# A change to a kernel

A Trainium2 kernel in raw Bass. Each change is traced through the code before it is run; then its result is given, and at the end why.

## The inputs

From the reference program:

~~~python
kernel_name = 'mk_macaron_d1_jaxref_r4_429858'
_drawn_inputs = setup_inputs
def setup_inputs(seed: int=0):
    np.random.seed(seed)
    _w = jnp.asarray
    def _L0_attn_setup():
        import jax, jax.numpy as jnp
        import numpy as np
        def _sin_rpe(Lq, d_model, dtype):
            inv_freq = 1.0 / 10000.0 ** (jnp.arange(0, d_model, 2, dtype=jnp.float32) / d_model)
            pos = jnp.arange(-(Lq - 1), Lq, dtype=jnp.float32)
            ang = pos[:, None] * inv_freq[None, :]
            emb = jnp.zeros((2 * Lq - 1, d_model), dtype=jnp.float32)
            emb = emb.at[:, 0::2].set(jnp.sin(ang)).at[:, 1::2].set(jnp.cos(ang))
            return emb.astype(dtype)
        def _rel_shift(x):
            B, H, Lq, Lr = x.shape
            xp = jnp.concatenate([jnp.zeros((B, H, Lq, 1), x.dtype), x], axis=-1)
            xp = xp.reshape(B, H, Lr + 1, Lq)
            return xp[:, :, 1:].reshape(B, H, Lq, Lr)[..., Lr - Lq:]
        key = jax.random.key(seed)
        ks = jax.random.split(key, 7)
        B, Lq, D, H = (1, 512, 256, 16)
        d_head = D // H
        s = 0.02
        return {'w': jax.random.normal(ks[0], (B, Lq, D), jnp.float32), 'Wq': jax.random.normal(ks[1], (D, D), jnp.float32) * s, 'Wk': jax.random.normal(ks[2], (D, D), jnp.float32) * s, 'Wv': jax.random.normal(ks[3], (D, D), jnp.float32) * s, 'Wr': jax.random.normal(ks[4], (D, D), jnp.float32) * s, 'u_bias': jax.random.normal(ks[5], (H, d_head), jnp.float32) * 0.02, 'v_bias': jax.random.normal(ks[6], (H, d_head), jnp.float32) * 0.02}
    _L0_attn_in = _L0_attn_setup()
    def _L0_ffn_setup():
        import jax, jax.numpy as jnp
        import numpy as np
        TOP_K = 2
        key = jax.random.key(seed)
        k1, k2, k3, k4 = jax.random.split(key, 4)
        B_, S, D = (4, 2048, 256)
        E, R = (8, 16)
        x = jax.random.normal(k1, (B_, S, D), dtype=jnp.float32)
        Wg = jax.random.normal(k2, (D, E), dtype=jnp.float32) * 0.02
        A = jax.random.normal(k3, (E, D, R), dtype=jnp.float32) * 0.02
        Bm = jax.random.normal(k4, (E, R, D), dtype=jnp.float32) * 0.02
        return {'x': x, 'Wg': Wg, 'A': A, 'B': Bm}
    _L0_ffn_in = _L0_ffn_setup()
    _d = {'L0_attn_w': _L0_attn_in['w'], 'L0_attn_Wq': _L0_attn_in['Wq'], 'L0_attn_Wk': _L0_attn_in['Wk'], 'L0_attn_Wv': _L0_attn_in['Wv'], 'L0_attn_Wr': _L0_attn_in['Wr'], 'L0_attn_u_bias': _L0_attn_in['u_bias'], 'L0_attn_v_bias': _L0_attn_in['v_bias'], 'L0_ffn_Wg': _L0_ffn_in['Wg'], 'L0_ffn_A': _L0_ffn_in['A'], 'L0_ffn_B': _L0_ffn_in['B']}
    _x0 = _d['L0_attn_w']
    _d['L0_attn_w'] = jax.random.normal(jax.random.fold_in(jax.random.key(seed), 1), (2, 2048, 256), dtype=_x0.dtype)
    del _x0
    return _d
def setup_inputs(seed=0):
    import zlib
    import numpy as np
    out = dict(_drawn_inputs(seed))
    spreads = {}
    factors = {'L0_attn_Wq': 8.0,
     'L0_attn_Wk': 8.0,
     'L0_attn_Wv': 7.583,
     'L0_attn_Wr': 8.0,
     'L0_attn_u_bias': 8.0,
     'L0_attn_v_bias': 8.0,
     'L0_ffn_Wg': 3.617,
     'L0_ffn_A': 3.114,
     'L0_ffn_B': 3.123}
    for name, (base, spread) in spreads.items():
        noise = np.random.default_rng([zlib.crc32(name.encode()), seed]).standard_normal(out[name].shape)
        drawn = base * np.exp(spread * noise) if base else spread * noise
        out[name] = jnp.asarray(drawn.astype(out[name].dtype))
    for name, factor in factors.items():
        out[name] = (out[name] * factor).astype(out[name].dtype)
    return out
~~~

## The kernel

This version passes the check below. Parts that the changes do not touch are left out, as marked.

~~~python
from contextlib import ExitStack
import concourse.bass as bass
from concourse import mybir
ALU = mybir.AluOpType
ACT = mybir.ActivationFunctionType
AX = mybir.AxisListType
F32 = mybir.dt.float32
BF16 = mybir.dt.bfloat16
U32 = mybir.dt.uint32
P = 128
Q_PARTS = (0, 0, 0, 1, 1, 2)
EPS = 1e-5
def build_program(nc, x, wq_t, wk_t, wv_t, wr_t, u_bias, bias_blocks, w_in, w_out, pos_t, ident, fold, iota, out):
    NB, L, D = x.shape
    E = iota.shape[2]
    ER = w_out.shape[0]
    R = ER // E
    H, DH = 16, D // 16
    KT = D // P
    NI = L // P
    NPOS = 2 * L
    WIN = L + P
    TG = 4
    GT = TG * P
    GB = L // GT
    NG = NB * GB
    HEADS = NB * H
    STACK = len(Q_PARTS) * DH
    VW = DH + 1
    SCALE = float(DH) ** -0.5
    NEG = -3.0e38
    BANK = 512
    assert (P, D, DH, KT, ER) == (128, 256, 16, 2, 128)
    ctx = ExitStack()
    with ctx:
        def sb(name, shape, dt=F32):
            return ctx.enter_context(nc.sbuf_tensor(name, shape, dt))
        def sem(name):
            return ctx.enter_context(nc.semaphore(name))
        def banks(c, tag):
            return [c.enter_context(nc.psum_tensor(f"bank{i}_{tag}", [P, BANK], F32)) for i in range(8)]
        qu_parts = nc.dram_tensor("qu_parts", (3, HEADS * DH, L), BF16, kind="Internal").ap()
        k_parts = nc.dram_tensor("k_parts", (3, HEADS * DH, L), BF16, kind="Internal").ap()
        pos_parts = nc.dram_tensor("pos_parts", (3, H * DH, NPOS), BF16, kind="Internal").ap()
        pos_bias_parts = nc.dram_tensor("pos_bias_parts", (3, H, NPOS), BF16, kind="Internal").ap()
        v_heads = nc.dram_tensor("v_heads", (HEADS, P, NI * VW), F32, kind="Internal").ap()
        x_one = nc.dram_tensor("x_one", (NB, L, D), F32, kind="Internal").ap()
        attended = nc.dram_tensor("attended", (HEADS, P, NI * DH), F32, kind="Internal").ap()
# ... lines 49 to 52 left out
        def token_tiles(ap):
            return ap.rearrange("b (n p) d -> p (b n) d", p=P)
        def by_head(ap):
            return ap.rearrange("p (h d) -> p h d", h=H)
        NORM_STEPS = 2 * TG + 1
        FFN_STEPS = NORM_STEPS + 3 * TG + 7
        LANES = 2
        NPAIR = GB // LANES
        def in_step(*lanes):
            while lanes:
                lanes = [lane for lane in lanes if next(lane, "ended") != "ended"]
        def two_banks(bank, lane):
            return bank[2 * lane:2 * lane + 2] * 2
        def ffn_buffers(c, banks_of_lane, tag):
            def s(name, shape, dt=F32):
                return c.enter_context(nc.sbuf_tensor(f"{name}_{tag}", shape, dt))
            return dict(
                bank=banks_of_lane,
                norm=s("normed", [P, TG, D]), norm_t=s("normed_t", [P, KT, GT]),
                stats=s("stats", [P, TG, 6]), mean_var=s("mean_var", [P, TG, 2]), rstd=s("rstd", [P, TG]),
                var=s("var", [P, TG]), root=s("root", [P, TG]),
                logits=s("logits", [P, TG, E]), top=s("top", [P, TG, 8]), top_i=s("top_i", [P, TG, 8], U32),
                top_f=s("top_f", [P, TG, 2]), diff=s("diff", [P, TG]), ex=s("ex", [P, TG]),
                den=s("den", [P, TG]), w=s("w_top", [P, 2, TG]), mask=s("mask", [P, 2, TG, E]),
                gate=s("gate", [P, TG, E]), hw=s("hw", [P, TG, ER]), hw_t=s("hw_t", [P, GT]))
        def ffn_sems(tag):
            names = ("var", "rooted", "normed", "norm_tp", "norm_t", "hidden", "diff", "exp", "gated", "gated_tp", "gated_t",
                     "ffn", "chain", "y")
            return {n: sem(f"{n}_{tag}") for n in names}
        def wait_apart(eng, semaphore, count):
            eng.wait_ge(semaphore, count)
            eng.nop(nofuse=True)
# ... lines 85 to 102 left out
        def pairs(one_bank, width):
            return one_bank[:, 0:2 * width].rearrange("p (t c) -> p t c", t=2)
        def root(act, B, S, no):
            act.wait_ge(S["var"], no)
            act.activation(B["root"][:, :], B["var"][:, :], ACT.Sqrt).then_inc(S["rooted"], 1)
# ... lines 108 to 167 left out
        def ffn_act(act, B, S, g, no):
            root(act, B, S, no)
            yield
            for kt in range(KT):
                act.wait_ge(S["norm_tp"], g * KT + (kt + 1))
                act.copy(B["norm_t"][:, kt, :], B["bank"][kt][:, :]).then_inc(S["norm_t"], 1)
            yield
            act.wait_ge(S["diff"], g + 1)
            act.activation(B["ex"][:, :], B["diff"][:, :], ACT.Exp).then_inc(S["exp"], 1)
            yield
            act.wait_ge(S["gated_tp"], g + 1)
            act.copy(B["hw_t"][:, :], B["bank"][0][:, :]).then_inc(S["gated_t"], 1)
        def transpose_normed(pe, B, transposed):
            for kt in range(KT):
                for t in range(TG):
                    last = pe.matmul(B["bank"][kt][:, t * P:(t + 1) * P], lhsT=B["norm"][:, t, kt * P:(kt + 1) * P],
                                     rhs=ident_sb[:, :], is_transpose=True, start=True, stop=True)
                last.then_inc(transposed, 1)
# ... lines 186 to 208 left out
        FT, RING = 4, 6
        GQ = FT * P
        QW = GQ + 16
        RUNS = ((0, 3), (3, 2), (5, 1))
        NLOAD = 16 * len(RUNS)
        def first_of_head(name, shape, dt=BF16):
            return ctx.enter_context(nc.sbuf_tensor(name, shape, dt))
# ... lines 216 to 224 left out
        def load_same(sp, dst, src, row, lo, n, loaded):
            for first, count in RUNS:
                part = Q_PARTS[first]
                sp.dma_start(dst[first * DH:(first + count) * DH, 0:n],
                             src[part:part + 1, bass.ds(row, DH), lo:lo + n].rearrange("s r n -> r s n")
                             .to_broadcast([DH, count, n]))\
                    .then_inc(loaded, 16)
        def load_apart(sp, dst, src, row, n, loaded, runs):
            for first, count in runs:
                sp.dma_start(dst[first * DH:(first + count) * DH, 0:n],
                             src[0:count, bass.ds(row, DH), 0:n].rearrange("s r n -> r s n")).then_inc(loaded, 16)
        def load_head_bias(sp, dst, head, loaded):
            sp.dma_start(dst[STACK:STACK + 3, :].rearrange("s (o n) -> s o n", o=1),
                         pos_bias_parts[:, bass.ds(head, 1), :]).then_inc(loaded, 16)
        def load_values(sp, dst, head, loaded):
            sp.dma_start(dst[:, :, :].rearrange("p t w -> p (t w)"),
                         v_heads[bass.ds(head, 1), :, :].rearrange("o p n -> p (o n)")).then_inc(loaded, 16)
        with ExitStack() as c1:
            def s1(name, shape, dt=F32):
                return c1.enter_context(nc.sbuf_tensor(name, shape, dt))
# ... lines 245 to 248 left out
            QB = 32
            blocks_sb = s1("blocks_sb", [P, 2, KT, QB])
            pos_sb = s1("pos_sb", [P, 2, KT, BANK])
            NPJ = 2 * KT
            NSPLIT = 2 * KT
            NPC = NPOS // BANK
            PER_BANK = P // QB
            ROUNDS = NG // LANES
            bank = banks(c1, "one")
            LB, LS = [], []
# ... lines 259 to 280 left out
            def chunks_in(slot):
                return len(range(slot, NPC, NSPLIT)) + (PER_BANK if slot == NPC % NSPLIT else 0)
            SPLIT_AT = 6
            SPLITS = list(range(SPLIT_AT, SPLIT_AT + NSPLIT))
            SLOTS = 18
            POS_SLOTS = (0, 0, 0, 0, 4, 8, 11, 14, 17)
            def pos_bank(m):
                return bank[4 + m]
            def bias_bank(lane):
                return bank[6 + lane]
            def by_round(first, first_slots, second, second_slots, positions):
                for i in range(ROUNDS + 1):
# ... lines 293 to 295 left out
                    for slot in range(SLOTS):
                        if i == 0:
                            for c, at in enumerate(POS_SLOTS):
                                if at == slot:
                                    positions(c)
                        for slots, lane in both:
                            if slot in slots:
                                next(lane, "ended")
            def batch_and_group(lane, i):
                return i // NPAIR, i % NPAIR * LANES + lane
            @block.sync
            def _(sp):
                def load_pos(c):
                    sp.dma_start(pos_sb[:, c % 2],
                                 pos_t[:, c * BANK:(c + 1) * BANK].rearrange("(k p) n -> p k n", p=P))\
                        .then_inc(pos_loaded[c % 2], 16)
                def store_pos(c):
                    for m, (B, S) in enumerate(zip(LB, LS)):
                        sp.wait_ge(S["part3"], c + 1)
                        sp.dma_start(pos_parts[:, m * P:(m + 1) * P, c * BANK:(c + 1) * BANK].rearrange("s r n -> r s n"),
                                     B["part"][:, c % NSPLIT]).then_inc(S["stored"][c % NSPLIT], 16)
                def store_pos_bias():
                    for lane, (B, S) in enumerate(zip(LB, LS)):
                        sp.wait_ge(S["part3"], NPC + 1)
                        for i in range(PER_BANK):
                            first = (lane * PER_BANK + i) * BANK
                            sp.dma_start(pos_bias_parts[:, :, first:first + BANK].rearrange("s h n -> h s n"),
                                         B["part"][i * QB:i * QB + H, NPC % NSPLIT])\
                                .then_inc(S["stored"][NPC % NSPLIT], 16)
# ... lines 325 to 335 left out
                def load_x(b):
                    sp.dma_start(x_all[:, b * NI:(b + 1) * NI, :], x[b].rearrange("(n p) d -> p n d", p=P))\
                      .then_inc(x_loaded[b], 16)
# ... lines 339 to 341 left out
                def positions(c):
                    if 1 < c < NPC:
                        for S in LS:
                            sp.wait_ge(S["projected"], c - 1)
                        load_pos(c)
                    if c < NB:
                        load_x(c)
                    if c:
                        store_pos(c - 1)
                    if c == NPC:
                        store_pos_bias()
                def store_values(B, S, i, b, q):
                    sp.wait_ge(S["v_out"], (i + 1) * TG)
                    sp.dma_start(v_heads[b * H:(b + 1) * H, :, q * (TG * VW):(q + 1) * (TG * VW)]
                                 .rearrange("h p n -> p h n"),
                                 B["v"][:, :, :, :].rearrange("p h t w -> p h (t w)")).then_inc(S["v_stored"], 16)
                def first(lane, i):
                    B, S = LB[lane], LS[lane]
                    b, q = batch_and_group(lane, i)
                    sp.wait_ge(S["y"], (i + 1) * TG)
                    sp.dma_start(token_tiles(x_one)[:, (b * GB + q) * TG:(b * GB + q + 1) * TG, :],
                                 B["x_one"][i % 2][:, :, :]).then_inc(S["x_one_stored"], 16)
                    yield
                def second(lane, i):
                    B, S = LB[lane], LS[lane]
                    b, q = batch_and_group(lane, i)
                    if lane == 0 and i == ROUNDS - 1:
                        load_first_head()
                    for j in range(NSPLIT):
                        if j == KT and i == ROUNDS - 1:
                            store_values(B, S, i, b, q)
                        if lane == LANES - 1 and i == ROUNDS - 1:
                            sp.wait_ge(part3_last, j + 1)
                        else:
# ... lines 376 to 383 left out
                def load_first_head():
# ... lines 385 to 388 left out
                    sp.wait_ge(q_padded, 2 * RING)
                    load_apart(sp, pos[0], pos_parts, 0, NPOS, head_pos_loaded[0], RUNS)
                    load_head_bias(sp, pos[0], 0, head_pos_loaded[0])
                    load_same(sp, q[0], qu_parts, 0, 0, QW, q_loaded[0])
                    load_apart(sp, ks[0], k_parts, 0, L, ks_loaded[0], RUNS)
                    for j in range(1, FT):
                        load_same(sp, q[j], qu_parts, 0, j * GQ, GQ if j == FT - 1 else QW, q_loaded[j])
# ... lines 396 to 403 left out
            def _(pe):
                def project_bias(c):
                    lane, i = c // PER_BANK, c % PER_BANK
                    for m, (B, S) in enumerate(zip(LB, LS)):
                        pe.wait_ge(S["proj_out"], c + 1)
                        last = pe.matmul(bias_bank(lane)[i * QB:(i + 1) * QB, :], lhsT=blocks_sb[:, 1, m, :],
                                         rhs=B["proj"][:, c % NPJ, :], start=(m == 0), stop=(m == KT - 1))
                    last.then_inc(biased, 1)
# ... lines 412 to 427 left out
                def first(lane, i):
                    B, S = LB[lane], LS[lane]
                    if i:
                        pe.wait_ge(S["y"], i * TG)
                    yield from ffn_pe(pe, B, S, i, w_in_sb, w_out_sb)
                def second(lane, i):
                    B, S = LB[lane]["second"], LS[lane]
# ... lines 435 to 465 left out
            def _(act):
# ... lines 467 to 485 left out
                def first(lane, i):
                    yield from ffn_act(act, LB[lane], LS[lane], i, i + 1)
                def second(lane, i):
                    B, S = LB[lane], LS[lane]
# ... lines 490 to 496 left out
                    def project_out(j):
                        act.wait_ge(S["projected"], i * NPJ + (NPC + j + 1))
                        act.copy(B["proj"][:, j, :], two["bank"][j % 2][:, :]).then_inc(S["proj_out"], 1)
                    def part_1(j):
                        act.wait_ge(S["proj_out"], i * NPJ + (NPC + j + 1))
                        act.wait_ge(S["stored"][j], 16 * (i + 1 + chunks_in(j)))
                        act.activation(B["part"][:, j, 0, :], B["proj"][:, j, :], ACT.Identity,
                                       scale=1.0 if j < KT else -1.0, bias=bias_sb[:, j:j + 1] if j < KT else 0.0)\
                            .then_inc(S["part1"], 1)
# ... lines 506 to 520 left out
                    yield
                    for t in range(TG):
                        act.wait_ge(S["v_projected"], 2 * i + (t // 2 + 1))
                        if t == 0:
                            act.wait_ge(S["v_stored"], 16 * (i + 1))
                        act.copy(B["v"][:, :, t, 0:DH], by_head(pairs(two["bank"][t // 2], D)[:, t % 2, :]))\
                           .then_inc(S["v_out"], 1)
                by_round(first, [1, 4, 8, 15], second, [1, 4, 5] + SPLITS + [SPLIT_AT + NSPLIT], positions)
            @block.vector
            def _(dve):
                def rest_1(B, S, number, slot, p, by, op):
                    dve.wait_ge(S["part1"], number + 1)
                    whole = B["proj"][:, p, :] if p is not None else bias_bank(LS.index(S))[:, :]
                    dve.scalar_tensor_tensor(B["rest"][:, slot, :], whole, by, B["part"][:, slot, 0, :],
                                             op, ALU.subtract).then_inc(S["rest1"], 1)
                for i in range(RING):
                    dve.memset(q[i][0:STACK, GQ:QW], 0.0).then_inc(q_padded, 1)
                    dve.memset(q[i][STACK:STACK + 3, :], 1.0).then_inc(q_padded, 1)
                dve.wait_ge(w_loaded, 16 * 11)
                dve.tensor_tensor(blocks_sb[:, 1, :, :], blocks_sb[:, 1, :, :], blocks_sb[:, 0, :, :], ALU.subtract)\
                   .then_inc(blocks_ready, 1)
                def positions(c):
                    for B, S in zip(LB, LS):
                        if c >= NSPLIT:
                            dve.wait_ge(S["part3"], c - NSPLIT + 1)
                        rest_1(B, S, c, c % NSPLIT, c % NPJ if c < NPC else None, -1.0, ALU.mult)
                def first(lane, i):
                    B, S = LB[lane], LS[lane]
                    b, q = batch_and_group(lane, i)
                    dve.wait_ge(x_loaded[b], 16)
                    yield from ffn_dve(dve, B, S, i, i * FFN_STEPS, i + 1,
                                       lambda t: by_head(x_all[:, b * NI + q * TG + t, :]),
                                       lambda t: by_head(B["x_one"][i % 2][:, t, :]), S["x_one_stored"])
                def second(lane, i):
                    B, S = LB[lane], LS[lane]
                    wait_apart(dve, S["y"], (i + 1) * TG)
                    yield from layer_norm(dve, B["second"], S["second"], i * NORM_STEPS, i + 1,
                                          lambda t: by_head(B["x_one"][i % 2][:, t, :]), S["normed2"])
                    yield
                    for j in range(NSPLIT):
                        dve.wait_ge(S["part3"], i * NSPLIT + (NPC + 1 + j - (NSPLIT - 1)) if i else NPC + 1)
                        rest_1(B, S, i * NSPLIT + (NPC + 1 + j), j, j,
                               bias_sb[:, j:j + 1] if j < KT else -1.0, ALU.add if j < KT else ALU.mult)
                        if lane == LANES - 1 and i == ROUNDS - 1:
                            dve.wait_ge(S["rest1"], i * NSPLIT + (NPC + 1 + j + 1))
                            dve.tensor_copy(B["part"][:, j, 1, :], B["rest"][:, j, :]).then_inc(part2_last, 1)
                            dve.wait_ge(part2_last, j + 1)
                            dve.tensor_tensor(B["part"][:, j, 2, :], B["rest"][:, j, :], B["part"][:, j, 1, :],
                                              ALU.subtract).then_inc(part3_last, 1)
                        yield
                by_round(first, list(range(4)) + list(range(5, 15)) + [SLOTS - 1], second, list(range(4)) + SPLITS,
                         positions)
            @block.gpsimd
            def _(pool):
                for B, S in zip(LB, LS):
                    pool.memset(B["v"][:, :, :, DH:VW], 1.0).then_inc(S["v_padded"], 1)
                def parts_2_and_3(B, S, number, slot):
                    wait_apart(pool, S["rest1"], number + 1)
                    pool.tensor_copy(B["part"][:, slot, 1, :], B["rest"][:, slot, :]).then_inc(S["part2"], 1)
                    pool.wait_ge(S["part2"], number + 1)
                    pool.tensor_tensor(B["part"][:, slot, 2, :], B["rest"][:, slot, :], B["part"][:, slot, 1, :],
                                       ALU.subtract).then_inc(S["part3"], 1)
                for c in range(NPC + 1):
                    for B, S in zip(LB, LS):
                        parts_2_and_3(B, S, c, c % NSPLIT)
                for i in range(ROUNDS):
                    for j in range(NSPLIT):
                        for B, S in zip(LB, LS[:-1] if i == ROUNDS - 1 else LS):
                            parts_2_and_3(B, S, i * NSPLIT + (NPC + 1 + j), j)
        QUAD, SRC = 32, 2
        MWIN = L + QUAD
        to_move = sb("to_move", [P, SRC * FT, MWIN])
        to_move_runs = to_move[:, :, :].rearrange("p t w -> p (t w)")
        x_again = to_move_runs[:, 0:NB * NI * D].rearrange("p (n d) -> p n d", d=D)
        attended_sb = to_move_runs[:, NB * NI * D:2 * NB * NI * D].rearrange("p (h t d) -> p h t d", h=HEADS, t=NI)
        x_again_loaded = [sem(f"x_one_loaded{b}") for b in range(NB)]
        assert 2 * NB * NI * D <= SRC * FT * MWIN and HEADS * NI * DH == NB * NI * D
        with ExitStack() as c2:
            def s2(name, shape, dt=F32):
                return c2.enter_context(nc.sbuf_tensor(name, shape, dt))
            def ps2(name, width):
                return c2.enter_context(nc.psum_tensor(name, [P, width], F32))
            CLUSTER = 4
            MOVE_ORDER = [CLUSTER * c + i for i in range(CLUSTER) for c in range(QUAD // CLUSTER)]
            DST, HALVES = 3, 2
            NK, NH = L // BANK, 2
            HALF = L // NH
            TILES, GROUPS = HEADS * NI, HEADS * NI // FT
            ITEMS = FT * NK + 1
            NT = 12 * NI
            FIRST, STEPS = 4, 2
            PAIR = NB * NI
            POS_AHEAD, AC_AHEAD = 11, 2
            PSL = 4
            assert FIRST + STEPS * NT < TILES - 3 * NI // 2 and NT % (FT * DST) == 0 and NT % (FT * RING) == 0 and NT % (2 * PAIR) == 0
            low = s2("low", [P, 16, NH])
            score = s2("score", [P, DST * FT, MWIN])
            ks.append(s2("ks1", [STACK, L], BF16))
            pos.append(s2("pos1", [STACK + 3, NPOS], BF16))
            vs.append(s2("vs1", [P, NI, VW]))
            prob_t = s2("prob_t", [P, PSL, BANK])
            acc_sb = s2("acc_sb", [P, FT * P])
            rden = s2("rden", [P, FT])
            head_out = s2("head_out", [P, 2, NI, DH])
            POS = [ps2(f"pos_bank{i}", BANK) for i in range(3)]
            AC = ps2("ac_bank", HALF)
            PT = [ps2(f"pt_bank{i}", BANK) for i in range(2)]
            ACC = ps2("acc_bank", FT * P)
            pos_loaded = head_pos_loaded
            output_stored = [sem(f"output_stored{u}") for u in range(2)]
            moved = [sem(f"moved{i}") for i in range(DST)]
            acc_zeroed = sem("acc_zeroed")
            pos_full, pos_out = sem("pos_full"), sem("pos_out")
            ac_full, added, exped = sem("ac_full"), sem("added"), sem("exped")
            turned, weighed = sem("turned"), sem("weighed")
            copied, copied_act = sem("copied"), sem("copied_act")
            acc_out, fin_full, fin_used, inverted = sem("acc_out"), sem("fin_full"), sem("fin_used"), sem("inverted")
            block = c2.enter_context(nc.Block())
            def tile_steps(eng, body, past):
                for k in range(FIRST):
                    body(0, k)
                with eng.Fori(0, STEPS) as step:
                    for k in range(FIRST, FIRST + NT):
                        body(step, k)
                for k in range(FIRST, TILES - STEPS * NT + past):
                    body(STEPS, k)
            def there(step, n, per_step=NT, total=TILES):
                return not isinstance(step, int) or 0 <= step * per_step + n < total
            def group_there(step, j):
                return there(step, j, NT // FT, GROUPS)
            def head_there(step, h):
                return there(step, h, NT // NI, HEADS)
            def tile(step, k):
                return step * NT + k
            def group(step, j):
                return step * (NT // FT) + j
            def use_of_q(step, j):
                return step * (NT // FT // RING) + j // RING
            def use_of_two(step, n, per_step):
                return step * (per_step // 2) + n // 2
            def wait_copied(eng, step, k, c):
                done, names = (copied_act, BY_ACT) if (k % FT, c) in BY_ACT else (copied, BY_DVE)
                eng.wait_ge(done, group(step, k // FT) * len(names) + (names.index((k % FT, c)) + 1))
            def use_of_dst(step, j):
                return step * (NT // FT // DST) + j // DST
            def slot(k):
                return k % (DST * FT)
            MADE_AT = (range(0), range(0, 6), range(6, 12), range(12, ITEMS))
            FOLD_AT = MADE_AT[0].stop
            ACT_COPIES = ((1, 3), (), (3,), (3,))
            COPIES = [(k, c) for k in range(FT) for c in range(NK)]
            BY_ACT = [(k, c) for k, c in COPIES if c in ACT_COPIES[k]]
            BY_DVE = [(k, c) for k, c in COPIES if c not in ACT_COPIES[k]]
            def fold_no(k):
                return (k - FT) // FT
            def ring(m):
                return POS[(m + (m >= FOLD_AT)) % 3]
            def made_at(k, h):
                items = MADE_AT[k % FT]
                middle = (items.start + items.stop) // 2
                return range(items.start, middle) if h == 0 else range(middle, items.stop)
            RUN = FT * MWIN - QUAD
            score_runs = score[:, :, :].rearrange("p t w -> p (t w)")
            @block.gpsimd
            def _(pool):
                def move(step, j):
                    wait_apart(pool, pos_out, group(step, j) * ITEMS + ITEMS)
                    if there(step, FT * (j - DST)):
                        wait_apart(pool, turned, tile(step, FT * (j - DST + 1)) * NK)
                    src, dst = j % SRC * FT, j % DST * FT
                    first = src * MWIN + QUAD - 1
                    for s in MOVE_ORDER:
                        pool.dma_start(score_runs[s::QUAD, dst * MWIN:dst * MWIN + RUN],
                                       to_move_runs[s::QUAD, first - s:first - s + RUN]).then_inc(moved[j % DST], 16)
                for j in range(DST):
                    move(0, j)
                with pool.Fori(0, STEPS) as step:
                    for j in range(DST, DST + NT // FT):
                        move(step, j)
                for j in range(DST, GROUPS - STEPS * (NT // FT)):
                    move(STEPS, j)
            @block.sync
            def _(sp):
                def head(step, h):
                    return h % NB * H + step * (NT // PAIR) + h // NB
                def load_q(step, j):
                    load_same(sp, q[j % RING], qu_parts, head(step, j // FT) * DH, j % FT * GQ,
                              GQ if j % FT == FT - 1 else QW, q_loaded[j % RING])
                def load_ks(step, h, runs):
                    load_apart(sp, ks[h % 2], k_parts, head(step, h) * DH, L, ks_loaded[h % 2], runs)
                def load_pos(step, pair, runs):
                    load_apart(sp, pos[pair % 2], pos_parts, (step * (NT // PAIR) + pair) * DH, NPOS, pos_loaded[pair % 2], runs)
                def load_pos_bias(step, pair):
                    load_head_bias(sp, pos[pair % 2], step * (NT // PAIR) + pair, pos_loaded[pair % 2])
                def load_vs(step, h):
                    load_values(sp, vs[h % 2], head(step, h), vs_loaded[h % 2])
                def store(step, h):
                    sp.dma_start(attended[bass.ds(head(step, h), 1), :, :].rearrange("o p n -> p (o n)"),
                                 head_out[:, h % 2].rearrange("p t d -> p (t d)")).then_inc(output_stored[h % 2], 16)
                POS_RUN_AT = (4, 7, 10)
                KS_FIRST, KS_RUN_AT, VS_AT = 13, (0, 2, 5), 9
                def positions_made(step, k):
                    wait_apart(sp, pos_full, group(step, k // FT) * ITEMS + (k % FT + 1) * NK + (k % FT == FT - 1))
                def contents_made(step, k):
                    wait_apart(sp, ac_full, tile(step, k) * NH + NH)
                def body(step, k):
                    if isinstance(step, int) and tile(step, k) == TILES - 4:
                        load_stage_two()
                    j = k // FT + RING - 1
                    if k % FT == 1 and group_there(step, j):
                        if k >= FT:
                            contents_made(step, k - 2)
                        load_q(step, j)
                    pair = k // PAIR + 1
                    if k % PAIR in POS_RUN_AT and there(step, pair * PAIR):
                        if k % PAIR == POS_RUN_AT[0]:
                            positions_made(step, k + POS_AHEAD)
                        load_pos(step, pair, [RUNS[POS_RUN_AT.index(k % PAIR)]])
                        if k % PAIR == POS_RUN_AT[-1]:
                            load_pos_bias(step, pair)
                    at = (k + NI - KS_FIRST) % NI
                    h = (k + NI - KS_FIRST) // NI + 1
                    if at in KS_RUN_AT and h > 1 and head_there(step, h):
                        if at == 0:
                            contents_made(step, k + AC_AHEAD)
                        load_ks(step, h, [RUNS[KS_RUN_AT.index(at)]])
                    h = k // NI + 1
                    if k % NI == VS_AT and head_there(step, h):
                        wait_apart(sp, weighed, tile(step, k) * NK)
                        load_vs(step, h)
                    h = (k - 3) // NI - 1
                    if k % NI == 3 and head_there(step, h):
                        wait_apart(sp, fin_used, group(step, (h + 1) * FT))
                        store(step, h)
                def load_stage_two():
                    for d in range(DST):
                        sp.wait_ge(moved[d], 16 * QUAD * len(range(d, GROUPS, DST)))
                    for b in range(NB):
                        sp.wait_ge(output_stored[b], 16 + 16 * (HEADS // 2 - 1))
                    for b in range(NB):
                        sp.dma_start(x_again[:, b * NI:(b + 1) * NI, :], token_tiles(x_one)[:, b * NI:(b + 1) * NI, :])\
                          .then_inc(x_again_loaded[b], 16)
                        sp.dma_start(attended_sb[:, b * H:(b + 1) * H - 1].rearrange("p h t d -> p h (t d)"),
                                     attended[b * H:(b + 1) * H - 1].rearrange("h p n -> p h n"))\
                          .then_inc(x_again_loaded[b], 16)
                for u in range(2):
                    sp.sem_inc(output_stored[u], 16)
                for j in range(FT, RING - 1):
                    load_q(0, j)
                load_ks(0, 1, RUNS)
                tile_steps(sp, body, 4)
                for u in range(2):
                    sp.wait_ge(output_stored[u], 16 * (HEADS // 2) + 16)
            @block.tensor
            def _(pe):
                def quads(dst, col, step, k, first, width):
                    u, i = k // PAIR % 2, k % NI
                    for row in range(0, P, QUAD):
                        moves = P - QUAD - row
                        split = min(max((i + 1) * P - moves - first, 0), width)
                        at = (NI - 1 - i) * P + moves + first
                        for lo, hi, ahead in ((0, split, 0), (split, width, 1)):
                            if hi > lo:
                                q0 = i % FT * P + row + ahead
                                last = pe.matmul(dst[row:row + QUAD, col + lo:col + hi],
                                                 lhsT=q[k // FT % RING][:, q0:q0 + QUAD],
                                                 rhs=pos[u][:, at + lo:at + hi], start=True, stop=True)
                    return last
                def positions(step, j, m):
                    number = group(step, j) * ITEMS + m
                    k, c = j * FT + m // NK, m % NK
                    if m == 0:
                        pe.wait_ge(q_loaded[j % RING], use_of_q(step, j) * NLOAD + NLOAD)
                    if m == 0 and k % PAIR == 0:
                        pe.wait_ge(pos_loaded[k // PAIR % 2], use_of_two(step, k // PAIR, NT // PAIR) * (NLOAD + 16) + (NLOAD + 16))
                    if m == FOLD_AT + 2:
                        i = j - POS_AHEAD // FT - 2
                        if group_there(step, i):
                            pe.wait_ge(fin_used, group(step, i) + 1)
                    elif m == FOLD_AT or m == FOLD_AT + 1:
                        if j or not isinstance(step, int):
                            pe.wait_ge(pos_out, number - 1)
                    elif j or m > 2 or not isinstance(step, int):
                        pe.wait_ge(pos_out, number - 2)
                    if m < ITEMS - 1:
                        last = quads(ring(m), 0, step, k, c * BANK, BANK)
                    else:
                        for f in range(FT):
                            last = quads(ring(m), f * QUAD, step, j * FT + f, L, QUAD)
                    last.then_inc(pos_full, 1)
                def fold(step, k):
                    j = fold_no(k)
                    pe.wait_ge(acc_out, group(step, j) + 1)
                    if there(step, k + 1 + POS_AHEAD):
                        pe.wait_ge(pos_out, group(step, (k + 1 + POS_AHEAD) // FT) * ITEMS + (FOLD_AT - 2))
                    else:
                        pe.wait_ge(pos_out, GROUPS * ITEMS)
                        pe.wait_ge(fin_used, group(step, j))
                    for f in range(FT):
                        last = pe.matmul(POS[FOLD_AT % 3][:, f * VW:(f + 1) * VW],
                                         lhsT=acc_sb[:, f * P:(f + 1) * P], rhs=fold_sb[:, 0:VW], start=True, stop=True)
                    last.then_inc(fin_full, 1)
                def content(step, k, h):
                    u, i = k // NI % 2, k % NI
                    if h == 0 and k % NI == 0:
                        pe.wait_ge(ks_loaded[u], use_of_two(step, k // NI, NT // NI) * NLOAD + NLOAD)
                    if k or h:
                        pe.wait_ge(added, tile(step, k) * NH + h)
                    for c in range(HALF // BANK):
                        first = h * HALF + c * BANK
                        last = pe.matmul(AC[:, c * BANK:(c + 1) * BANK],
                                         lhsT=q[k // FT % RING][0:STACK, i % FT * P:(i % FT + 1) * P],
                                         rhs=ks[u][:, first:first + BANK], start=True, stop=True)
                    last.then_inc(ac_full, 1)
                def turn(step, k, c):
                    if c % 2 == 0:
                        pe.wait_ge(exped, tile(step, k) * NH + (c // 2 + 1))
                    if c > 1:
                        wait_copied(pe, step, k, c - 2)
                    elif there(step, k - 1):
                        wait_copied(pe, step, k - 1, c + 2)
                    for t in range(4):
                        last = pe.matmul(PT[c % 2][:, t * P:(t + 1) * P],
                                         lhsT=score[:, slot(k), c * BANK + t * P:c * BANK + (t + 1) * P],
                                         rhs=ident_sb[:, :], is_transpose=True, start=True, stop=True)
                    last.then_inc(turned, 1)
                def weigh(step, k, c):
                    f = k % FT
                    if c == 0 and k % NI == 0:
                        pe.wait_ge(vs_loaded[k // NI % 2], use_of_two(step, k // NI, NT // NI) * 16 + 16)
                    if c == 0 and f == 0 and there(step, k - FT):
                        pe.wait_ge(acc_out, group(step, k // FT))
                    elif c == 0 and k == 0:
                        pe.wait_ge(acc_zeroed, 1)
                    wait_copied(pe, step, k, c)
                    for t in range(4):
                        last = pe.matmul(ACC[t * QUAD:t * QUAD + VW, f * P:(f + 1) * P],
                                         lhsT=vs[k // NI % 2][:, 4 * c + t, :], rhs=prob_t[:, c, t * P:(t + 1) * P],
                                         start=(c == 0), stop=(c == NK - 1))
                    last.then_inc(weighed, 1)
                def body(step, k):
                    n = k + POS_AHEAD
                    for h in range(2):
                        if there(step, k):
                            turn(step, k, 2 * h)
                            turn(step, k, 2 * h + 1)
                        weighs = k - 1 + h
                        if there(step, weighs):
                            weigh(step, weighs, 2 - 2 * h)
                            weigh(step, weighs, 3 - 2 * h)
                        if there(step, n):
                            for m in made_at(k, h):
                                positions(step, n // FT, m)
                        if h and k % FT == 0 and group_there(step, fold_no(k)):
                            fold(step, k)
                        if there(step, k + AC_AHEAD + h):
                            content(step, k + AC_AHEAD + h, 1 - h)
                pe.wait_ge(q_padded, 2 * RING)
                for j in range((POS_AHEAD + 1) // FT):
                    for m in range(ITEMS):
                        positions(0, j, m)
                for k in range(AC_AHEAD):
                    for h in range(NH):
                        content(0, k, h)
                content(0, AC_AHEAD, 0)
                tile_steps(pe, body, 2)
            @block.scalar
            def _(act):
                act.sem_inc(fin_full, 1)
                def take(step, j, m):
                    if m == 0 and group_there(step, j - SRC):
                        act.wait_ge(moved[(j - SRC) % DST], use_of_dst(step, j - SRC) * (16 * QUAD) + 16 * QUAD)
                    act.wait_ge(pos_full, group(step, j) * ITEMS + (m + 1))
                    at, f, c = j % SRC * FT, m // NK, m % NK
                    if m < ITEMS - 1:
                        act.copy(to_move[:, at + f, c * BANK:(c + 1) * BANK], ring(m)[:, :]).then_inc(pos_out, 1)
                    else:
                        act.copy(to_move[:, at:at + FT, L:MWIN],
                                 ring(m)[:, 0:FT * QUAD].rearrange("p (f w) -> p f w", w=QUAD)).then_inc(pos_out, 1)
                def exponential(step, k, h):
                    if h == 0:
                        act.wait_ge(added, tile(step, k) * NH + NH)
                    cols = score[:, slot(k), h * HALF:(h + 1) * HALF]
                    act.activation(cols, cols, ACT.Exp, bias=low[:, slot(k), NH - 1:NH], scale=-1.0)\
                        .then_inc(exped, 1)
                def copy(step, k, c):
                    act.wait_ge(turned, tile(step, k) * NK + (c + 1))
                    if there(step, k - 1):
                        act.wait_ge(weighed, tile(step, k - 1) * NK + (c + 1))
                    act.copy(prob_t[:, c, :], PT[c % 2][:, :]).then_inc(copied_act, 1)
                def sums_out(step, k):
                    j = (k - FT) // FT
                    act.wait_ge(weighed, tile(step, k) * NK)
                    act.wait_ge(fin_full, group(step, j) + 1)
                    act.copy(acc_sb[:, :], ACC[:, :]).then_inc(acc_out, 1)
                def body(step, k):
                    n = k + POS_AHEAD
                    if there(step, k + 1):
                        exponential(step, k + 1, 0)
                    if k % FT == 0 and group_there(step, k // FT - 1):
                        sums_out(step, k)
                    for h in range(2):
                        if there(step, n):
                            for m in made_at(k, h):
                                take(step, n // FT, m)
                        if h == 0 and there(step, k) and 1 in ACT_COPIES[k % FT]:
                            copy(step, k, 1)
                        if h == 0 and there(step, k + 1):
                            exponential(step, k + 1, 1)
                        if h == 0 and there(step, k) and NK - 1 in ACT_COPIES[k % FT]:
                            copy(step, k, NK - 1)
                for j in range((POS_AHEAD + 1) // FT):
                    for m in range(ITEMS):
                        take(0, j, m)
                for h in range(NH):
                    exponential(0, 0, h)
                tile_steps(act, body, 1)
            @block.vector
            def _(dve):
                def add(step, k, h):
                    if h == 0 and k % FT == 0:
                        dve.wait_ge(moved[k // FT % DST], use_of_dst(step, k // FT) * (16 * QUAD) + 16 * QUAD)
                    if h:
                        dve.wait_ge(added, tile(step, k) * NH + h)
                    wait_apart(dve, ac_full, tile(step, k) * NH + (h + 1))
                    cols = score[:, slot(k), h * HALF:(h + 1) * HALF]
                    dve.tensor_tensor_reduce(cols, AC[:, :], cols, SCALE,
                                             low[:, slot(k), h - 1:h] if h else -NEG, ALU.add, ALU.min,
                                             low[:, slot(k), h:h + 1]).then_inc(added, 1)
                def copy(step, k, c):
                    dve.wait_ge(turned, tile(step, k) * NK + (c + 1))
                    if there(step, k - 1):
                        dve.wait_ge(weighed, tile(step, k - 1) * NK + (c + 1))
                    dve.tensor_copy(prob_t[:, c, :], PT[c % 2][:, :]).then_inc(copied, 1)
                def finish(step, k):
                    j, h = (k - FT - 1) // FT, (k - FT - 1) // NI
                    dve.wait_ge(fin_full, group(step, j) + 2)
                    fin = POS[FOLD_AT % 3][:, 0:FT * VW].rearrange("p (f w) -> p f w", w=VW)
                    dve.reciprocal(rden[:, :], fin[:, :, DH]).then_inc(inverted, 1)
                    if j % FT == 0:
                        dve.wait_ge(output_stored[h % 2], use_of_two(step, h, NT // NI) * 16 + 16)
                    dve.wait_ge(inverted, group(step, j) + 1)
                    dve.tensor_tensor(head_out[:, h % 2, j % FT * FT:j % FT * FT + FT, :], fin[:, :, 0:DH],
                                      rden[:, :].rearrange("p (f o) -> p f o", o=1).to_broadcast([P, FT, DH]),
                                      ALU.mult).then_inc(fin_used, 1)
                def body(step, k):
                    n = k + AC_AHEAD
                    if k % FT == 1 and group_there(step, (k - FT - 1) // FT):
                        finish(step, k)
                    if there(step, n):
                        add(step, n, 0)
                    for h in range(NH):
                        if h and there(step, n):
                            add(step, n, 1)
                        for c in (2 * h, 2 * h + 1):
                            if there(step, k) and c not in ACT_COPIES[k % FT]:
                                copy(step, k, c)
                dve.memset(ACC[:, :], 0.0).then_inc(acc_zeroed, 1)
                for k in range(AC_AHEAD):
                    for h in range(NH):
                        add(0, k, h)
                tile_steps(dve, body, 3)
        with ExitStack() as c3:
            def s3(name, shape):
                return c3.enter_context(nc.sbuf_tensor(name, shape, F32))
            LANES2 = GB
            bank = banks(c3, "two")
            LB = [dict(ffn_buffers(c3, two_banks(bank, lane), f"two{lane}"), y=s3(f"y_sb{lane}", [P, TG, D]))
                  for lane in range(LANES2)]
            GROUPS_DONE = NB * NPAIR
            LS = [dict(LS[lane] if lane < LANES else ffn_sems(f"two{lane}"), y_stored=sem(f"y_stored{lane}"),
                       done=GROUPS_DONE if lane < LANES else 0) for lane in range(LANES2)]
            w_in_sb, w_out_sb = s3("w_in_sb2", [P, KT, E + ER]), s3("w_out_sb2", [P, D])
            def apart(lane):
                return dict(norm=s3(f"normed_b{lane}", [P, TG, D]), stats=s3(f"stats_b{lane}", [P, TG, 6]),
                            mean_var=s3(f"mean_var_b{lane}", [P, TG, 2]), rstd=s3(f"rstd_b{lane}", [P, TG]),
                            var=s3(f"var_b{lane}", [P, TG]), root=s3(f"root_b{lane}", [P, TG]))
            LB2 = [LB, [dict(B, **apart(lane)) for lane, B in enumerate(LB)]]
            LS2 = [LS, [dict(S, chain=sem(f"chain_b{lane}")) for lane, S in enumerate(LS)]]
            LN_STEPS, FFN_TO_GATED = 5, 10
            assert NB == 2
            def steps(lanes, count=None):
                if count is None:
                    in_step(*lanes)
                else:
                    for _ in range(count):
                        for lane in lanes:
                            next(lane)
# ... lines 1009 to 1030 left out
            def _(pe):
                def group(B, S, b):
                    if b:
                        pe.wait_ge(S["y"], (S["done"] + b) * TG)
                    yield from ffn_pe(pe, B, S, S["done"] + b, w_in_sb, w_out_sb)
                pe.wait_ge(w_loaded2, 16 * 2)
                for b in range(NB):
                    in_step(*(group(B, S, b) for B, S in zip(LB2[b], LS2[b])))
            @block.scalar
            def _(act):
                lanes = [[ffn_act(act, B, S, S["done"] + b, S["done"] + b + 1) for B, S in zip(LB2[b], LS2[b])]
                         for b in range(NB)]
                steps(lanes[0], 3)
                steps(lanes[1], 1)
                steps(lanes[0])
                steps(lanes[1])
            @block.vector
            def _(dve):
                def group(lane, b):
                    B, S = LB2[b][lane], LS2[b][lane]
                    base = (0 if b else S["done"] * FFN_STEPS) + TG
                    def x_tile(t):
                        return by_head(x_all[:, b * NI + lane * TG + t, :])
                    for t in range(TG):
                        dve.tensor_tensor(x_tile(t), x_tile(t), attended_sb[:, b * H:(b + 1) * H, lane * TG + t, :],
                                          ALU.add).then_inc(S["chain"], 1)
                    yield
                    wait_apart(dve, S["chain"], base)
                    yield from ffn_dve(dve, B, S, S["done"] + b, base, S["done"] + b + 1, x_tile, lambda t: by_head(B["y"][:, t, :]),
                                       S["y_stored"])
# ... lines 1061 to 1069 left out
def position_table(length, width):
    import numpy as np
    power = 10000.0 ** (np.arange(0, width, 2) / width)
    inv_freq = np.float32(1.0) / power.astype(np.float32)
    angle = np.arange(-(length - 1), length, dtype=np.float32)[:, None] * inv_freq[None, :]
    table = np.zeros((2 * length - 1, width), np.float32)
    table[:, 0::2], table[:, 1::2] = np.sin(angle), np.cos(angle)
    rows = np.concatenate([table[length - 1:], np.zeros((1, width), np.float32), table[:length - 1]])
    return np.ascontiguousarray(rows.T)
def bias_blocks(u_bias, v_bias):
    import numpy as np
    heads, width = u_bias.shape
    per_tile = 128 // width
    out = np.zeros((128, 2, heads // per_tile, 32), np.float32)
    for i, bias in enumerate((u_bias, v_bias)):
        for h in range(heads):
            row = h % per_tile * width
            out[row:row + width, i, h // per_tile, h] = bias[h]
    return out.reshape(128, -1)
def kernel(**inputs):
# ... lines 1090 to 1097 left out
    fold = np.tile(np.eye(32, dtype=np.float32), (4, 1))
# ... lines 1099 to 1110 left out
    args = {n: nc.dram_tensor(n, a.shape, mybir.dt.from_np(a.dtype), kind="ExternalInput").ap()
            for n, a in arrays.items()}
    out = nc.dram_tensor("out", x.shape, F32, kind="ExternalOutput").ap()
# ... lines 1114 to 1117 left out
~~~

## The check

Each version is built for the chip and then run in the instruction-level simulator with its race detector on. The run must end, and the outputs must be finite and agree with the reference within bounds. A version can fail by a data race, a semaphore race, a deadlock, NaN or inf, wrong values, a read of memory that it has not written, or a refusal by the build. The simulator fills memory that was never written with NaN and refuses most reads of bytes that still belong to an earlier tile.

## Change 1, to the kernel above

~~~diff
--- before.py
+++ after.py
@@ -718,7 +718,7 @@
                     sp.dma_start(attended[bass.ds(head(step, h), 1), :, :].rearrange("o p n -> p (o n)"),
                                  head_out[:, h % 2].rearrange("p t d -> p (t d)")).then_inc(output_stored[h % 2], 16)
                 POS_RUN_AT = (4, 7, 10)
-                KS_FIRST, KS_RUN_AT, VS_AT = 13, (0, 2, 5), 9
+                KS_FIRST, KS_RUN_AT, VS_AT = 13, (5, 9, 11), 9
                 def positions_made(step, k):
                     wait_apart(sp, pos_full, group(step, k // FT) * ITEMS + (k % FT + 1) * NK + (k % FT == FT - 1))
                 def contents_made(step, k):
@@ -741,8 +741,8 @@
                     at = (k + NI - KS_FIRST) % NI
                     h = (k + NI - KS_FIRST) // NI + 1
                     if at in KS_RUN_AT and h > 1 and head_there(step, h):
-                        if at == 0:
-                            contents_made(step, k + AC_AHEAD)
+                        if at == KS_RUN_AT[0]:
+                            contents_made(step, k - at + AC_AHEAD)
                         load_ks(step, h, [RUNS[KS_RUN_AT.index(at)]])
                     h = k // NI + 1
                     if k % NI == VS_AT and head_there(step, h):
~~~

### Trace

1. Hunk 1 changes `KS_RUN_AT` from `(0, 2, 5)` to `(5, 9, 11)`. It moves the three key loads of each head (`RUNS` rows into `ks[h % 2]`, semaphore `ks_loaded[h % 2]`). Hunk 2 moves the guard from `at == 0` to `at == KS_RUN_AT[0]` and waits on `ac_full` for tile `k - at + AC_AHEAD`.

2. Constants: L=2048, NI=16, HEADS=32, TILES=512, NT=192, FIRST=4, STEPS=2, NLOAD=48. For SP, `tile_steps(sp, body, 4)` runs k=0..3 with step 0, then the loop over step 0 and 1 with k=4..195, then step 2 with k=4..131.

3. Is the guard still right? `at = (k + 3) % 16`, `h = (k + 3) // 16 + 1`. At k=18, at=5 and h=2; the wait is `contents_made(step, 15)`, so `ac_full` >= 32. Head 0 covers tiles 0..15, so all reads of `ks[0]` have ended before the overwrite. Runs 1 and 2 follow at k=22 and k=24 on the same SP stream, behind that wait. The overwrite hazard closes.

4. Are the loads early enough for head 2? PE issues `content(step, 32, 0)` in its body k=29. SP reaches k=24 after waits such as `contents_made(step, 19)` at k=21 and `fin_used` >= 4 at k=19. The latter comes from `finish` at vector k=17, for group 3. None depends on head 2's keys. Closed for the middle of a trip.

5. May two loads in flight fill one count of `ks_loaded`? The Trainium skill's DMA page warns that overlapping DMAs on one semaphore can make a partial count pass. PE waits only for multiples of 48 covering all three runs. The next load into that buffer (h=4, k=50) waits for tile 47's content, which lies after PE's wait for head 2. Closed.

6. Does every head get three runs across the loop edge? The active positions are now k%16 = 2, 6, 8. Within k=4..195, h=2 takes 18, 22, 24; h=12 takes 178, 182, 184. For h=13, at=5 falls on k=194, since 197//16+1=13. Its at=9 and at=11 would be k=198 and k=200, past the body's last k of 195.

7. Does the next trip pick them up? Those tiles are step 1, k=6 and k=8. There at=9 and 11, but h = 9//16+1 = 1 and 11//16+1 = 1. The line `if at in KS_RUN_AT and h > 1 and head_there(step, h):` excludes h=1, and k and h are Python integers, so no DMA is emitted for them in the loop body. The initial `load_ks(0, 1, RUNS)` sits before `tile_steps` and serves only head 1. The former positions k=189, 191, 194 all fit in the body, so this gap is new.

8. Count `ks_loaded[1]`. Initial head 1 gives 48. Step 0 gives h=3, 5, 7, 9, 11: 5*48=240, total 288. Then h=13 at k=194 gives one run, 16: total 304.

9. What does PE ask? `content(1, 16, 0)` is tile 208, the first of head index 13, with u=1. Its wait is `use_of_two(1, 1, 12) * NLOAD + NLOAD` = 6*48+48 = 336. The semaphore holds 304.

10. Can a later load supply the missing 32? The next load into `ks[1]` is step 1, h=3, first run at k=34. Before it SP waits `contents_made(1, 31)`, tile 223, so `ac_full` >= 448. PE cannot pass tile 208, so `ac_full` stops at 416. Loads at step 1, k=18, 22, 24 are for h=2 and raise `ks_loaded[0]` only. No other printed line increments `ks_loaded[1]`. SP and PE wait for each other, possibly with SP stopped earlier by another `ac_full` wait.

11. Could stale keys be read first, giving wrong values instead? PE's wait stands before the head's first matmul, so the incomplete `ks[1]` is not used. `load_first_head` is partly left out, but its `ks[0]` load prints and concerns `ks_loaded[0]`. The remaining left-out parts belong to earlier or later stages.

12. Weighing: the guard and the buffer reuse hold, while the loads of the head crossing the loop edge are incomplete on every schedule. No race or bad value is met earlier. The forecast is a hang in the second loop trip, with PE waiting for 336 against 304.

Verdict before the run: it deadlocks (chance of passing: 2 in 100).

### Result

The version deadlocked.

~~~text
DeadlockException: Deadlock detected!
simulate(): machine quiescent with 6 timeline(s) still parked — deadlock:
  Core 0: PE waits for SP, SP waits for DVE, DVE waits for PE.
  The program has branches, so an instruction said to be still to come may never run.
  Core 0: PE is stuck at I-57303 (FusedRegOps, just before kernel.py:831): ks_loaded1 (Sem109) is 304 and must be >= 336. SP I-6153 (DMACopy, kernel.py:234) adds 16 on each pass of its loop, and SP is stuck in that loop at I-6036; 24 more instructions would add to it.
  Core 0: SP is stuck at I-6036 (EventSemaphore, just before kernel.py:718): fin_used (Sem211) is 51 and must be >= 52. DVE I-47057 (TensorTensor, kernel.py:963) adds 1 on each pass of its loop, and DVE is stuck in that loop at I-47399; 79 more instructions would add to it.
  Core 0: DVE is stuck at I-47399 (EventSemaphore, just before kernel.py:947): ac_full (Sem202) is 416 and must be >= 417. PE I-8408 (Matmult, kernel.py:831) adds 1 on each pass of its loop, and PE is stuck in that loop at I-57303; 626 more instructions would add to it.
  Core 0: PL is stuck at I-2764 (EventSemaphore, just before kernel.py:693): pos_out (Sem201) is 924 and must be >= 935. ACT I-38127 (TensorCopy, kernel.py:896) adds 1 on each pass of its loop, and ACT is stuck in that loop at I-38458; 1291 more instructions would add to it.
  Core 0: ACT is stuck at I-38458 (TensorCopy, kernel.py:896): pos_full (Sem200) is 924 and must be >= 925. PE I-8510 (Matmult, kernel.py:785) adds 1 on each pass of its loop, and PE is stuck in that loop at I-57303; 1291 more instructions would add to it.
~~~

## Trying a fix

Steps 6 to 9 found this fault: `ks_loaded1` is 304 and must be >= 336 because `h > 1` drops both loads after the loop edge. The repair must emit them at k=6 and k=8, without loading head 1 twice in step 0.

~~~diff
--- before.py
+++ after.py
@@ -741,5 +741,5 @@
                     at = (k + NI - KS_FIRST) % NI
                     h = (k + NI - KS_FIRST) // NI + 1
-                    if at in KS_RUN_AT and h > 1 and head_there(step, h):
+                    if at in KS_RUN_AT and (h > 1 or k >= FIRST) and head_there(step, h):
                         if at == KS_RUN_AT[0]:
                             contents_made(step, k - at + AC_AHEAD)
@@ -768,5 +768,5 @@
                 for j in range(FT, RING - 1):
                     load_q(0, j)
-                load_ks(0, 1, RUNS)
+                load_ks(0, 1, RUNS[:1])
                 tile_steps(sp, body, 4)
                 for u in range(2):
~~~

Head 1 now gets 16 before the loop and 32 at k=6 and k=8. Heads 3 to 11 add 240, k=194 adds 16 and the next trip adds 32: 336. `head(step, 13)` equals the next trip's `head(step, 1)`, and the guard at k=194 precedes all three runs. The new risk is head 1 arriving late in step 0, but SP at k=8 needs PE only through about k=4, while PE asks at k=13. Chance of passing: 93 in 100.

The patched version passed the check.

The run confirms that the loads complete and the outputs agree; the patched version was not run on a chip. The patch cures the fault and keeps the change's three positions. It gives up only the early issue of head 1's last two runs, now at k=6 and k=8. No run tested either edit alone. `load_pos` and `load_vs` have positions that lose no load at the edge, so nothing else needs mending.

## Why change 1 failed

The deciding rule, from the code, is that a wait needs enough increments that are reachable before it. The line's `h > 1` leaves out head 1, which in step 0 is loaded before `tile_steps`, but the body applies it to h=1 in every trip. In the original it was harmless: it left out only k=2, which is before the loop, and h=13 loaded at k=189, 191 and 194, all inside the body. A chip would hang as well (not run): the Trainium skill's page on debugging hangs lists unsatisfiable semaphore waits as a cause.

The trace in hindsight. The forecast was right. Steps 6 and 7 decided it, and steps 8 and 9 gave exactly the message's numbers.

Steps 10 and 12 hold in cause. One hedge in step 10 does not fit the run: "SP stopped earlier by another `ac_full` wait". The `ac_full` wait at step 1, k=18 asks for tile 207, 416, and is met. SP stops at k=19 on `fin_used`, 48+4 = 52 against 51. So of the h=2 loads at k=18, 22 and 24, only the first is issued.

The result bears out step 11: PE parks before any stale key is read. The deciding steps did not rest on left-out lines.

To carry over. When prefetches in a rolled loop move to later positions, list which ones cross the loop edge, check that a build-time guard meant for the first trip does not drop them in later trips, and compare the semaphore total with the first wait of the next trip.
